# A change to a kernel

A Trainium2 kernel in raw Bass. Each change is traced through the code before it is run; then its result is given, and at the end why.

## The inputs

From the reference program:

~~~python
kernel_name = 'mk_hybrid_d1_jaxref_r8_9f4598'
~~~

The reference program's inputs, by name, type and shape:

~~~text
L0_attn_a_x: float32 [8, 512, 128]
L0_attn_a_W_attn: float32 [128, 384]
L0_attn_a_b_attn: float32 [384]
L0_attn_a_W_proj: float32 [128, 128]
L0_attn_a_b_proj: float32 [128]
L0_attn_b_WQ: float32 [128, 128]
L0_attn_b_WK: float32 [128, 128]
L0_attn_b_WV: float32 [128, 128]
L0_ffn_expert_sel: float32 [64, 128]
L0_ffn_keys: float32 [64, 128, 128]
L0_ffn_values: float32 [64, 128, 128]
~~~

## The kernel

This version passes the check below. Parts that the changes do not touch are left out, as marked.

~~~python
from contextlib import ExitStack
import concourse.bass as bass
from concourse import mybir
F32 = mybir.dt.float32
BF16 = mybir.dt.bfloat16
I32 = mybir.dt.int32
U32 = mybir.dt.uint32
ALU = mybir.AluOpType
ACT = mybir.ActivationFunctionType
AX = mybir.AxisListType
ENG = mybir.EngineType
P = 128
B, T, C = 8, 512, 128
TT = T // P
NT = B * TT
NH, HD = 16, 8
NP = NH // 2
NE, TOPK = 64, 4
ROWS = B * T * TOPK
HALF = B // 2
PAGES = 128
assert PAGES * P >= ROWS // 2 + NE * (P - 1)
G = 4
U = 6
# ... lines 25 to 33 left out
NEG = -1e30
# ... lines 35 to 49 left out
    for it in range(FIRST_IT, LAST_IT + 1):
        for _, _, name, off in JOBS:
# ... lines 52 to 58 left out
WIN = 192
# ... lines 60 to 65 left out
        before = sum(n for i in table for p, n in enumerate(table[i]) if (i, p) < (it, place))
        if it in table:
# ... lines 68 to 71 left out
def bank_numbers():
    n, out = [0] * 8, {}
    for it in range(-1, LAST_IT_B + 1):
        for bank, name, off in BJOBS:
            if there_is(name, it + off):
# ... lines 77 to 83 stand in the diff
def uses(n, u):
    return (n - u + U - 1) // U
def sent_count(layer, b):
# ... lines 87 to 90 left out
def e_bank(first, layer, half, n):
    return first + (n % 2 if e_depth(layer, half) == 2 else 0)
def slots():
# ... lines 94 to 100 stand in the diff
        def sb(name, shape, dt=F32):
            return ctx.enter_context(nc.sbuf_tensor(name, shape, dt))
        def sem(name):
            return ctx.enter_context(nc.semaphore(name))
        qd = nc.dram_tensor("q_parts", [2, NH, 64, T], BF16).ap()
        kd = nc.dram_tensor("k_parts", [2, NH, 64, T], BF16).ap()
# ... lines 107 to 109 left out
        x = sb("x_res", [P, NT, C])
        arena = sb("arena", [P, 26624])
# ... lines 112 to 118 stand in the diff
        yout = arena[:, 512 * U:1024 * U].rearrange("p (u n) -> p u n", u=G * U)
        xtt = arena[:, 6144:7168].rearrange("p (b n) -> p b n", b=2)
        ktile = arena[:, 7168:8192].rearrange("p (b n) -> p b n", b=2)
        hidt = arena[:, 8192:9216].rearrange("p (b n) -> p b n", b=2)
        band = arena[:, 9216:9504].bitcast(BF16).rearrange("p (t n) -> p t n", t=3)
        vaug = sb("v_aug", [P, 2, TT, NH, 32])
# ... lines 125 to 134 stand in the diff
        wb = sb("w_b", [P, 3 * C])
# ... lines 136 to 145 stand in the diff
        mv0 = sb("mv0", [P, TT, 2])
        rs0 = sb("rs0", [P, TT])
# ... lines 148 to 152 left out
        ropea = sb("rope_a", [P, 2, T])
        ropeb = sb("rope_b", [P, 2, T])
        parts = sb("parts", [P, 3, 2, T], BF16)
# ... lines 156 to 161 stand in the diff
        mt = sb("max_t", [32, 2, T], BF16)
        yrc = sb("y_recip", [P, NH])
        ytwo = sb("y_tok_and_t", [P, 2, T])
# ... lines 165 to 176 stand in the diff
        pages = sb("pages_held", [P, 2, NE])
        shift = sb("page_shift", [P, 2, NE])
# ... lines 179 to 183 left out
        first = sb("page_first", [P, NE])
        step2 = sb("shift_step", [P, NE])
# ... lines 186 to 191 stand in the diff
        owner4 = sb("owner_parts", [P, HALF])
        owner4b = sb("owner_wrap", [P, HALF])
        owner = sb("page_owner", [P, 1])
# ... lines 195 to 200 stand in the diff
        dest = sb("dest", [P, NT * TOPK], I32)
        tile_e = sb("tile_experts", [1, 2 * PAGES], I32)
# ... lines 203 to 217 left out
        ps = ctx.enter_context(nc.psum_tensor("ps", [P, 8, 512], F32))
        misc = ps[:, 7, :]
        miscb = ps[0:32, 7, :].bitcast(BF16)
        pv = ps[:, 6, :]
        in_x = sem("in_x")
        in_w = sem("in_w")
        consts = sem("consts")
        consts_v = sem("consts_v")
        rows_init = sem("rows_init")
        misc_ready = sem("misc_ready")
        misc_free = sem("misc_free")
# ... lines 229 to 234 stand in the diff
        pool_split = sem("pool_split")
        act_split = sem("act_split")
        parts_out = sem("parts_out")
        qk_landed = [sem(f"qk_landed{i}") for i in range(4)]
        s1_ready = sem("s1_ready")
        s1_free = sem("s1_free")
        mrow_seq = sem("mrow_seq")
        mrow_out = [sem(f"mrow_out{i}") for i in range(2)]
        mrow_landed = [sem(f"mrow_landed{i}") for i in range(4)]
        s2_ready = sem("s2_ready")
        exp_done = sem("exp_done")
        sel_done = sem("sel_done")
        pv_done = sem("pv_done")
        pv_evac = sem("pv_evac")
        yrc_done = sem("yrc_done")
# ... lines 250 to 255 stand in the diff
        sent = [[sem(f"sent{h}_{i}") for i in range(2)] for h in range(2)]
# ... lines 257 to 263 left out
        ew_in = sem("expert_weights_in")
# ... lines 265 to 277 left out
        sum_seq = sem("sum_seq")
# ... lines 279 to 286 stand in the diff
            return (it - 2, 0) if k == 7 else (it - 3, k + 1)
        def evacuated(name, b):
            bank, n = bjob[name, b]
# ... lines 290 to 301 left out
        block = ctx.enter_context(nc.Block())
        @block.sync
        def _(sp):
            sp.dma_start(x[:, 0:TT, :], x_d.rearrange("(t p) c -> p t c", p=P)[:, 0:TT, :]).then_inc(in_x, 16)
            for dst, src in ((w[:, :], w_d), (bcol[:, :], bcol_d), (trig_col[:, :], trig_col_d),
# ... lines 307 to 313 stand in the diff
            sp.wait_ge(consts_v, NCONSTV)
            for par in range(2):
                for d in (qd, kd):
                    sp.dma_start(d[par, :, 56:64, :], czero).then_inc(rows_init, 16)
                sp.dma_start(qd[par, :, 32:40, :], czero).then_inc(rows_init, 16)
                sp.dma_start(kd[par, :, 35:40, :], czero[0:80, :]).then_inc(rows_init, 16)
                sp.dma_start(kd[par, :, 32:35, :], cone).then_inc(rows_init, 16)
            def write_parts(b):
                par = b % 2
                sp.wait_ge(act_split, 4 * b + 4)
# ... lines 324 to 330 stand in the diff
                        if part is not None:
                            sp.dma_start(d[par, :, 8 * gi:8 * gi + 8, :], part[:, n, :]).then_inc(parts_out, 16)
            def load_parts(g):
                b, hf, s = g // 2, g % 2, g % 4
                sp.wait_ge(parts_out, 192 * (b + 1))
                sp.wait_ge(rows_init, 160)
                if g >= 4:
# ... lines 338 to 346 stand in the diff
                sp.wait_ge(misc_free, job[name] + 1)
                sp.dma_start(md[s], mt[:, g % 2, :]).then_inc(mrow_out[g % 2], 16)
                sp.wait_ge(mrow_out[g % 2], 16 * (g // 2 + 1))
                for hb in range(2):
                    sp.dma_start(qs[64 * hb + 32:64 * hb + 36, s, :, :],
                                 md[s].rearrange("(r h q) n -> h q r n", h=2, q=4)[hb]).then_inc(mrow_landed[s], 16)
            def expert_weights(dst, src, lo, hi):
                sp.dma_start(dst[:, C * lo:C * hi].rearrange("p (e n) -> p e n", e=hi - lo),
# ... lines 355 to 361 stand in the diff
                    max_rows(2 * it + 1)
# ... lines 363 to 371 left out
                if (it, k) == (5, 5):
# ... lines 373 to 378 stand in the diff
                for i in range(2):
                    sp.wait_ge(sent[half][i], sent_count(layer, HALF - 2 + i))
                if (layer, half) == (0, 0):
                    sp.wait_ge(pv_done, 4 * B)
# ... lines 383 to 403 left out
        def _(pe):
# ... lines 405 to 408 left out
            def scores_kq(pr, u):
                g, p = pr // 4, pr % 4
                s = g % 4
                if p == 0 and u == 0:
                    pe.wait_ge(mrow_landed[s], 32 * (g // 4 + 1))
                v = 5 * pr + u
                if v >= 3:
# ... lines 416 to 439 stand in the diff
                pe.wait_ge(sel_done, 2 * grp + 2)
# ... lines 441 to 446 stand in the diff
                        at = {0: 1024 * hb, 1: 1024 * hb + 512, 3: 1024 * hb + 896, 2: 2048 + 256 * hb}[j]
                        mm = pe.matmul(ps[32 * q:32 * q + 32, 6, P * j:T],
                                       vaug[:, b % 2, j, 4 * (grp % 4) + q, :],
                                       prob[:, grp % 2, q // 2, at:at + width], start=(j == 0), stop=(j == 3))
                mm.then_inc(pv_done, 1)
            def logits(bank):
                for t in range(TT):
                    mm = pe.matmul(bank[:, NE * t:NE * t + NE], ntt[:, P * t:P * t + P], esel[:, :], start=True, stop=True)
                return mm
            def ranks(bank, layer, b):
                pe.wait_ge(msum_done, B * layer + b + 1)
# ... lines 458 to 462 left out
                for t in range(TT):
                    mm = pe.matmul(bank[:, NE * TT:NE * TT + NE], onesb[:, :], msum[:, t, :], start=(t == 0), stop=(t == TT - 1))
                return mm
            def page_table(bank, layer, half):
                pe.wait_ge(own_seq, 5 * (2 * layer + half) + 5)
                return pe.matmul(bank[0:1, 0:PAGES], owner[:, :], ident[:, :], start=True, stop=True)
            def run(name, b):
# ... lines 470 to 476 stand in the diff
                    src = {"XT": xn0, "NT": xn1, "YT": ytok}[name]
                    if name != "YT":
                        pe.wait_ge(ln0 if name == "XT" else ln1, 13 * b + 13)
                    if name == "NT":
                        src = xn1[:, b % 2]
                    for t in range(TT):
                        mm = pe.transpose(misc[:, P * t:P * t + P], src[:, t, :], ident[:, :])
# ... lines 484 to 496 left out
                elif name == "LG":
                    mm = logits(misc)
                elif name == "RK":
                    mm = ranks(misc, 0, b)
                elif name == "TB":
                    mm = page_table(misc, 0, b // HALF)
                mm.then_inc(misc_ready, 1)
            def expert_step(layer, half, s):
                if s == 0:
                    pe.wait_ge(*table_made(layer, half))
# ... lines 507 to 513 stand in the diff
                def bank_wait(done, n):
# ... lines 515 to 526 left out
                if 1 <= s <= GROUPS:
# ... lines 528 to 532 left out
                    for i in range(G):
                        mm = pe.matmul(ps[:, e_bank(2, layer, half, n), P * i:P * i + P], ktile[:, v, P * i:P * i + P], xtt[:, v, P * i:P * i + P],
                                       start=True, stop=True)
                    mm.then_inc(h_ready, 1)
                if s >= 2:
# ... lines 538 to 541 left out
                    for i in range(G):
# ... lines 543 to 551 stand in the diff
                    if 0 <= pr < B * NP:
                        scores_kq(pr, u)
                    if 0 <= pr + NP < B * NP:
                        scores_qk(pr + NP, u)
                    if u == 0 and k % 2 and 0 <= pr - 3 < B * NP:
                        values((pr - 3) // 2)
                    for slot, unit, name, off in JOBS:
                        if (slot, unit) == (k, u) and there_is(name, it + off):
# ... lines 560 to 564 left out
            def attention_b(name, b):
                bank, n = bjob[name, b]
# ... lines 567 to 654 left out
        def _(act):
            def take(name, b):
                act.wait_ge(misc_ready, job[name, b] + 1)
            def fill(i):
# ... lines 659 to 662 left out
                act.dma_start(sorted_d[half][n * j:n * j + n, :].rearrange("(a p r) c -> p a (r c)", p=P, r=8),
                              zeros.unsqueeze(1).broadcast_to([P, n // (8 * P), 8 * C])).then_inc(filled[half], 16)
            def expert_step(layer, half, s):
                if s == 0:
# ... lines 667 to 673 stand in the diff
                    if n >= 2:
# ... lines 675 to 685 left out
            for it, k in slots():
                pr = 8 * it + k
                for u in range(5):
                    if 0 <= pr < B * NP:
                        grp, v = pr // 2, 5 * pr + u
                        if pr % 2 == 0 and u == 0 and grp >= 2:
                            act.wait_ge(pv_done, grp - 1)
                        act.wait_ge(s2_ready, v + 1)
                        nc.scalar.activation(prob[:, grp % 2, pr % 2, T * u:T * u + T], ps[:, v % 3, :], ACT.Exp,
                                             scale=SCALE_A).then_inc(exp_done, 1)
                    if u == 3 and k % 2 and 0 <= pr - 3 < B * NP:
                        grp = (pr - 3) // 2
                        b = grp // 4
                        act.wait_ge(pv_done, grp + 1)
# ... lines 700 to 702 left out
                    if (k, u) == (0, 1) and 0 <= it < B:
# ... lines 704 to 707 left out
                        nc.scalar.copy(mt[:, 1, :], miscb[:, 0:T]).then_inc(misc_free, 1)
# ... lines 709 to 714 stand in the diff
                    if (k, u) == (2, 2) and 0 <= it - 2 < B:
# ... lines 716 to 722 stand in the diff
                        b = it + 2
                        act.wait_ge(misc_free, job["K", b] + 1)
# ... lines 725 to 751 left out
            def attention_b(name, b):
# ... lines 753 to 768 left out
                elif name == "Q":
                    nc.scalar.copy(qt[b % 2], o).then_inc(free, 1)
                elif name == "V":
                    nc.scalar.copy(va[b % 2], o)
                    nc.scalar.copy(vb[b % 2][0:64, :], o[0:64, :]).then_inc(free, 1)
# ... lines 774 to 780 stand in the diff
                    if b:
                        bank, n = bjob["O", b - 1]
                        act.wait_ge(bank_ready[bank], n + 1)
# ... lines 784 to 813 left out
        def _(dve):
            def take(name, b):
                dve.wait_ge(misc_ready, job[name, b] + 1)
# ... lines 817 to 824 left out
            def ln_apply(src, mv, rs, dst, b, seq, rstd):
                dve.wait_ge(rstd, b + 1)
                for t in range(TT):
                    nc.vector.tensor_scalar(dst[:, t, :], src[:, t, :], mv[:, t, 0:1], rs[:, t:t + 1],
                                            ALU.subtract, ALU.mult).then_inc(seq, 1)
# ... lines 830 to 858 stand in the diff
                    at = 6 * n
# ... lines 860 to 864 left out
                    for m in range(2):
                        nc.vector.tensor_tensor(brot[:, m:m + 1], bcol[:, 2 * n + m:2 * n + m + 1], trig_col[:, m:m + 1],
                                                ALU.mult).then_inc(rotated, 1)
# ... lines 868 to 879 stand in the diff
                if i or b:
                    dve.wait_ge(misc_free, job[f"Y{i}", b])
                nc.vector.reciprocal(yrc[:, :], m[:, :, HD]).then_inc(yrc_done, 1)
                dve.wait_ge(yrc_done, 4 * b + i + 1)
# ... lines 884 to 904 stand in the diff
                                        iota_e[:, :].unsqueeze(1).broadcast_to([P, TT * TOPK, NE]),
                                        idxf[:, :, :].rearrange("p t s -> p (t s)").unsqueeze(2).broadcast_to([P, TT * TOPK, NE]),
# ... lines 907 to 917 stand in the diff
                taken = ends[:, h - 1, NE - 1:NE] if h else none_yet[:, 0:1]
                ranked = bank[:, 0:TT * NE].rearrange("p (t e) -> p t e", t=TT)
# ... lines 920 to 1002 left out
            def combine(layer, b):
                n = B * layer + b
                dve.wait_ge(yg_in[b % 2], 256 * (n // 2 + 1))
                for c in range(TOPK):
                    dve.wait_ge(combined, 16 * n + TT * c)
                    for t in range(TT):
                        xt = x[:, TT * b + t, :]
                        nc.vector.scalar_tensor_tensor(out=xt, in0=yg[:, b % 2, t, C * c:C * c + C],
                                                       scalar=top[:, TT * b + t, c:c + 1], in1=xt,
                                                       op0=ALU.mult, op1=ALU.add).then_inc(combined, 1)
            nc.vector.memset(czero, 0.0).then_inc(consts_v, 1)
            nc.vector.memset(cone, 1.0).then_inc(consts_v, 1)
# ... lines 1015 to 1031 stand in the diff
                        if pr % 4 == 3 and u == 4:
                            max_parts(pr // 4)
                    at = (k, u)
                    if at == (0, 2) and 0 <= last < B:
                        if last >= 2:
# ... lines 1037 to 1059 stand in the diff
                        take("RK", last)
                        positions(last, misc, misc_free, job["RK", last] + 1)
# ... lines 1062 to 1197 left out
                combine(1, b)
        @block.gpsimd
# ... lines 1200 to 1221 stand in the diff
                                     xn1[:, b % 2, n // TOPK, :], None).then_inc(sent[b // HALF][b % 2], 16)
            def gather(layer, b, lo=0, hi=TT * TOPK):
# ... lines 1224 to 1228 left out
                    pool.wait_ge(combined, 16 * (n - 1))
                for i in range(lo, hi):
# ... lines 1231 to 1237 stand in the diff
                    pool.wait_ge(ln1, 13 * (it - 2) + 9)
                    g.tensor_tensor(rs1[:, :], rs1[:, :], mhalf[:, :], ALU.pow).then_inc(rstd1, 1)
# ... lines 1240 to 1242 left out
                pr = 8 * it + k
# ... lines 1244 to 1321 left out
def kernel(**inputs):
# ... lines 1323 to 1326 left out
    swap = np.arange(C) ^ 1
    wa, ba = a["L0_attn_a_W_attn"], a["L0_attn_a_b_attn"]
    theta = (1.0 / np.float32(10000.0) ** (np.arange(0, HD, 2, dtype=np.float32) / np.float32(HD))).astype(np.float32)
    angle = (np.arange(C) // HD).astype(np.float32) * theta[(np.arange(C) % HD) // 2]
    sign = np.where(np.arange(C) % 2 == 0, -1.0, 1.0).astype(np.float32)
    trig = np.stack([np.cos(angle), np.sin(angle) * sign]).astype(np.float32)
# ... lines 1333 to 1340 stand in the diff
        "trig_col": trig.T,
        "wb": np.concatenate([a["L0_attn_b_WQ"], a["L0_attn_b_WK"], a["L0_attn_b_WV"]], axis=1),
# ... lines 1343 to 1353 left out
~~~

## The check

Each version is built for the chip and then run in the instruction-level simulator with its race detector on. The run must end, and the outputs must be finite and agree with the reference within bounds. A version can fail by a data race, a semaphore race, a deadlock, NaN or inf, wrong values, a read of memory that it has not written, or a refusal by the build. The simulator fills memory that was never written with NaN and refuses most reads of bytes that still belong to an earlier tile.

## Change 1, to the kernel above

~~~diff
--- before.py
+++ after.py
@@ -77,7 +77,8 @@
                 out[name, it + off] = bank, n[bank]
                 n[bank] += 1
     return out
-QK_UNITS = [[(0, 3, 0)], [(0, 0, 0), (0, 2, 128)], [(1, 3, 0)], [(1, 0, 0), (1, 2, 128)], [(0, 1, 0), (1, 1, 256)]]
+QK_UNITS = [[(1, 3, 0)], [(1, 2, 0), (1, 0, 384)], [(0, 3, 0)], [(0, 2, 0), (0, 0, 384)], [(0, 1, 0), (1, 1, 256)]]
+MASKED = [(384, 512), (256, 512), (384, 512), (256, 512), (128, 384)]
 KQ_UNITS = [[(0, 0, 0)], [(0, 1, 0), (0, 3, 384)], [(1, 0, 0)], [(1, 1, 0), (1, 3, 384)], [(0, 2, 0), (1, 2, 256)]]
 def group_number(layer, half, s):
     return GROUPS * (2 * layer + half) + s
@@ -94,7 +95,7 @@
     for it in range(FIRST_IT, LAST_IT + 1):
         for k in range(8):
             yield it, k
-def build(nc, x_d, w_d, bcol_d, bv_d, wproj_d, bproj_d, trig_row_d, trig_col_d, wqkv_b_d, esel_d, keys_d, values_d, out_d):
+def build(nc, x_d, w_d, bcol_d, wproj_d, bproj_d, trig_row_d, trig_col_d, wqkv_b_d, esel_d, keys_d, values_d, out_d):
     job = job_numbers()
     bjob = bank_numbers()
     with ExitStack() as ctx:
@@ -112,7 +113,7 @@
         prob = arena[:, 0:10240].rearrange("p (g r n) -> p g r n", g=2, r=2)
         zeros = arena[:, 10240:11264]
         qs = arena[:, 14336:18432].bitcast(BF16).rearrange("p (s r n) -> p s r n", s=4, r=4)
-        kz = arena[:, 18432:26624].bitcast(BF16).rearrange("p (s h r n) -> p s h r n", s=4, h=2, r=4)
+        kk = arena[:, 18432:22528].bitcast(BF16).rearrange("p (s r n) -> p s r n", s=4, r=4)
         vw = arena[:, 10240:18432]
         kw = arena[:, 18432:26624]
         xin = arena[:, 0:512 * U].rearrange("p (u n) -> p u n", u=G * U)
@@ -125,10 +126,9 @@
         yts = sb("y_heads", [P, 2, 4, T])
         w = sb("w_attn", [P, 5 * C])
         wqk = sb("w_qk", [P, 2, C])
-        bcol = sb("b_cols", [P, 4])
+        bcol = sb("b_cols", [P, 5])
         brot = sb("b_rotated", [P, 3])
         bqk = sb("b_qk", [P, 2])
-        bv = sb("b_v", [P, C])
         wproj = sb("w_proj", [P, C])
         bproj = sb("b_proj", [P, C])
         trig_col = sb("trig_col", [P, 2])
@@ -136,10 +136,10 @@
         esel = sb("expert_sel", [P, NE])
         ident = sb("ident", [P, P])
         identb = sb("identb", [P, P], BF16)
-        maskneg = sb("maskneg", [P, P], BF16)
+        maskneg = sb("maskneg", [P, 2, P], BF16)
         tri = sb("tri", [P, P], BF16)
         onesb = sb("onesb", [P, P], BF16)
-        iota_e = sb("iota_e", [P, NE])
+        iota_e = sb("iota_e", [P, NE], BF16)
         xn0 = sb("xn0", [P, TT, C])
         xn1 = sb("xn1", [P, 2, TT, C])
         st0 = sb("st0", [P, TT, 6])
@@ -156,6 +156,7 @@
         parth, partm, partl = (parts[:, i] for i in range(3))
         czero, cone = parth[:, 0, :], partm[0:48, 0, :]
         mx = sb("row_max", [P, TT, 8])
+        mblock = sb("block_max", [P, 8, TT])
         mneg = sb("row_neg", [P, TT, 8])
         mres = sb("row_rest", [P, TT, 8])
         mparts = sb("max_parts", [P, TT, 8, 4], BF16)
@@ -165,12 +166,14 @@
         ytok = ytwo[:, 0, :].rearrange("p (t c) -> p t c", t=TT)
         yt2 = ytwo[:, 1, :]
         wrot = ytok[:, 0:2, :]
+        bvrep = yt2[:, 2 * C:3 * C]
         trig_row = yt2[:, 0:2 * C].rearrange("p (a c) -> p a c", a=2)
         ntt = sb("xn1_t", [P, T])
         sg = sb("sigmoid", [P, TT, NE])
         top = sb("gates", [P, NT, 8])
         idx8 = sb("idx8", [P, TT, 8], U32)
-        idxf = sb("idxf", [P, TT, TOPK])
+        idxf = sb("idxf", [P, TT, TOPK], BF16)
+        best = sb("best_eight", [P, TT, 8])
         oh = sb("one_hot", [P, TT, TOPK, NE], BF16)
         msum = sb("chosen", [P, TT, NE], BF16)
         held = sb("rows_held", [P, 2, NE])
@@ -186,6 +189,7 @@
         moved = first
         room = sb("room_left", [P, NE])
         base1 = sb("base_old", [P, NE])
+        iota_f = room[:, :]
         none_yet = sb("none_yet", [P, NE])
         past = sb("past_room", [P, TT, NE])
         owned = past
@@ -195,6 +199,7 @@
         page_no = sb("page_no", [P, 1])
         ones_f = sb("ones_f", [P, NE])
         rpos = sb("rank_pos", [P, TT, NE])
+        two = rpos[:, :, :].rearrange("p t e -> p (t e)").bitcast(BF16).rearrange("p (t a e) -> p t a e", t=TT, a=2)
         prods = [v.rearrange("p (t s e) -> p t s e", t=TT, s=TOPK)
                  for v in (ropea[:, :, :].rearrange("p a n -> p (a n)"), ytwo[:, :, :].rearrange("p a n -> p (a n)"))]
         destf = sb("dest_f", [P, TT * TOPK])
@@ -229,6 +234,7 @@
         ln0 = sem("ln0")
         ln1 = sem("ln1")
         rotated = sem("rotated")
+        bias_ready = sem("bias_ready")
         rstd0 = sem("rstd0")
         rstd1 = sem("rstd1")
         xb_done = sem("xb_done")
@@ -250,6 +256,7 @@
         top_seq = sem("top_seq")
         oh_done = sem("oh_done")
         msum_done = sem("msum_done")
+        two_done = sem("two_done")
         pos_seq = sem("pos_seq")
         prod_done = sem("prod_done")
         dest_seq = sem("dest_seq")
@@ -279,8 +286,8 @@
         nrow_done = sem("nrow_done")
         expb_done = sem("expb_done")
         rinv_done = sem("rinv_done")
-        NCONST = 9
-        NCONSTV = 9
+        NCONST = 10
+        NCONSTV = 7
         NPOS = 16
         BANDS = 6
         def scatter_chunk(it, k):
@@ -307,7 +314,6 @@
                              (yt2[:, 0:2 * C], trig_row_d.unsqueeze(0).broadcast_to([P, 2 * C]))):
                 sp.dma_start(dst, src).then_inc(in_w, 16)
             sp.dma_start(x[:, TT:, :], x_d.rearrange("(t p) c -> p t c", p=P)[:, TT:, :]).then_inc(in_x, 16)
-            sp.dma_start(bv[:, :], bv_d.unsqueeze(0).broadcast_to([P, C])).then_inc(in_w, 16)
             sp.dma_start(bproj[:, :], bproj_d.unsqueeze(0).broadcast_to([P, C])).then_inc(in_w, 16)
             for dst, src in ((wproj[:, :], wproj_d), (wb[:, :], wqkv_b_d), (esel[:, :], esel_d)):
                 sp.dma_start(dst, src).then_inc(in_w, 16)
@@ -324,7 +330,7 @@
                 sp.wait_ge(pool_split, 4 * b + 4)
                 if b >= 2:
                     for g in (2 * b - 4, 2 * b - 3):
-                        sp.wait_ge(qk_landed[g % 4], 48 * (g // 4 + 1))
+                        sp.wait_ge(qk_landed[g % 4], 32 * (g // 4 + 1))
                 for d, n, groups in ((qd, 0, (parth, parth, parth, partm, None, partm, partl)),
                                      (kd, 1, (partl, partm, parth, parth, None, partm, parth))):
                     for gi, part in enumerate(groups):
@@ -338,9 +344,7 @@
                     sp.wait_ge(s2_ready, 20 * (g - 3))
                 hs = slice(8 * hf, 8 * hf + 8)
                 sp.dma_start(qs[:, s, :, :], qd[b % 2, hs].rearrange("(r h) q n -> (h q) r n", h=2)).then_inc(qk_landed[s], 16)
-                for hb in range(2):
-                    sp.dma_start(kz[64 * hb:64 * hb + 64, s, hb, :, :],
-                                 kd[b % 2, hs].rearrange("(r h) q n -> h q r n", h=2)[hb]).then_inc(qk_landed[s], 16)
+                sp.dma_start(kk[:, s, :, :], kd[b % 2, hs].rearrange("(r h) q n -> (h q) r n", h=2)).then_inc(qk_landed[s], 16)
             def max_rows(g):
                 name = ("MROW1" if g % 2 else "MROW0", g // 2)
                 s = g % 4
@@ -355,7 +359,7 @@
                              src[lo:hi].rearrange("e p n -> p e n")).then_inc(ew_in, 16)
             def freed_weights(s):
                 sp.wait_ge(s2_ready, 20 * (4 * B // 2 - 3 + s))
-                expert_weights(kw, keys_d, 16 * s, 16 * s + 16)
+                expert_weights(kw, keys_d, 8 * s, 8 * s + 8)
                 expert_weights(vw, values_d, 32 + 8 * s, 40 + 8 * s)
             for it, k in slots():
                 if k == 0 and 0 <= it < B:
@@ -373,6 +377,7 @@
                     for h in range(2):
                         sp.wait_ge(filled[h], 16 * FILLS // 2)
                     expert_weights(vw, values_d, 0, 32)
+                    expert_weights(kw, keys_d, 32, 64)
                 if k % 4 == 0 and 0 <= 2 * (it - 7) + k // 4 + 1 < 4:
                     freed_weights(2 * (it - 7) + k // 4 + 1)
             def expert_rows(layer, half):
@@ -416,24 +421,30 @@
                     pe.wait_ge(exp_done, v - 2)
                 for hb, j, at in KQ_UNITS[u]:
                     n = T - P * j
-                    mm = pe.matmul(ps[:, v % 3, at:at + n], kz[:, s, hb, p, P * j:P * j + P],
-                                   qs[:, s, p, P * j:T], start=True, stop=True)
+                    mm = pe.matmul(ps[:, v % 3, at:at + n], kk[64 * hb:64 * hb + 64, s, p, P * j:P * j + P],
+                                   qs[64 * hb:64 * hb + 64, s, p, P * j:T], start=True, stop=True)
                 mm.then_inc(s2_ready, 1)
             def scores_qk(pr, u):
                 g, p = pr // 4, pr % 4
                 s = g % 4
                 if p == 0 and u == 0:
-                    pe.wait_ge(qk_landed[s], 48 * (g // 4 + 1))
+                    pe.wait_ge(qk_landed[s], 32 * (g // 4 + 1))
                 parts = QK_UNITS[u]
                 n = 5 * pr + u
                 if n >= 3:
                     pe.wait_ge(s1_free, n - 2)
-                for hb, i, at in parts:
-                    m = P * (i + 1)
-                    pe.matmul(ps[:, 3 + n % 3, at:at + m], qs[:, s, p, P * i:P * i + P], kz[:, s, hb, p, 0:m],
-                              start=True, stop=False)
-                    mm = pe.matmul(ps[:, 3 + n % 3, at + m - P:at + m], identb[:, :], maskneg[:, :],
-                                   start=False, stop=True)
+                bank = ps[:, 3 + n % 3, :]
+                for order, (hb, i, at) in enumerate(parts):
+                    rows, first = slice(64 * hb, 64 * hb + 64), order == 0
+                    q = qs[rows, s, p, P * i:P * i + P]
+                    if (hb, i) == (1, 1):
+                        pe.matmul(bank[:, at:at + P], q, kk[rows, s, p, P:2 * P], start=first, stop=False)
+                        pe.matmul(bank[:, at + P:at + 2 * P], q, kk[rows, s, p, 0:P], start=False, stop=False)
+                    else:
+                        pe.matmul(bank[:, at:at + P * (i + 1)], q, kk[rows, s, p, 0:P * (i + 1)], start=first, stop=False)
+                lo, hi = MASKED[u]
+                mm = pe.matmul(bank[:, lo:hi], identb[:, :], maskneg[:, 0:(hi - lo) // P, :].rearrange("p a n -> p (a n)"),
+                               start=False, stop=True)
                 mm.then_inc(s1_ready, 1)
             def values(grp):
                 b = grp // 4
@@ -441,6 +452,8 @@
                 pe.wait_ge(misc_free, job["V", b] + 1)
                 if grp:
                     pe.wait_ge(pv_evac, grp)
+                else:
+                    pe.wait_ge(rotated, 14)
                 for j, width in ((0, 512), (1, 384), (2, 256), (3, 128)):
                     for q in range(4):
                         hb = q % 2
@@ -470,7 +483,7 @@
                 begin(name, b)
                 if name[:4] == "MROW":
                     g = 2 * b + (name == "MROW1")
-                    pe.wait_ge(mrow_seq, 5 * g + 5)
+                    pe.wait_ge(mrow_seq, 7 * g + 7)
                     for i in range(TT):
                         mm = pe.transpose(miscb[:, P * i:P * i + P], mparts[:, i, :, :].rearrange("p h s -> p (h s)"), identb[:, :])
                 elif name in ("XT", "NT", "YT"):
@@ -507,7 +520,7 @@
                     if (layer, half) == (0, 0):
                         pe.wait_ge(exp_done, 5 * B * NP)
                         pe.wait_ge(s1_free, 5 * B * NP)
-                        pe.wait_ge(ew_in, 16 * 9)
+                        pe.wait_ge(ew_in, 16 * 10)
                     if layer and e_depth(layer, half) == 2:
                         for i in (1, 3, 5):
                             pe.wait_ge(bank_free[i], max(n for k, n in bjob.values() if k == i) + 1)
@@ -543,9 +556,11 @@
                         mm = pe.matmul(ps[:, e_bank(4, layer, half, n), P * i:P * i + P], hidt[:, v, P * i:P * i + P], vw[:, bass.ds(cols[i], C)],
                                        start=True, stop=True)
                     mm.then_inc(y_ready, 1)
-            pe.wait_ge(in_w, 16 * 9)
+            pe.wait_ge(in_w, 16 * 8)
             pe.wait_ge(consts, NCONST)
             pe.wait_ge(consts_v, NCONSTV)
+            pe.wait_ge(rotated, 13)
+            pe.matmul(pv[:, 0:C], bvrep, wproj[:, :], start=True, stop=True).then_inc(bias_ready, 1)
             for it, k in slots():
                 pr = 8 * it + k
                 for u in range(5):
@@ -667,7 +682,7 @@
                     act.wait_ge(*table_made(layer, half))
                     if (layer, half) == (0, 0):
                         act.wait_ge(pv_done, 4 * B)
-                        act.wait_ge(ew_in, 16 * 9)
+                        act.wait_ge(ew_in, 16 * 10)
                 if s < GROUPS:
                     n = group_number(layer, half, s)
                     cols = [column_of(ENG.Activation, half, G * s + i) for i in range(G)]
@@ -709,6 +724,22 @@
                     if (k, u) == (0, 2) and 0 <= it + 2 < B:
                         take("XT", it + 2)
                         nc.scalar.copy(xnt[:, it % 2, 0:T], misc).then_inc(misc_free, 1)
+                    if (k, u) in ((1, 2), (1, 3)) and 0 <= it + 2 < B:
+                        b, n = it + 2, u - 2
+                        take("QK"[n], b)
+                        act.wait_ge(rotated, 12)
+                        if b:
+                            act.wait_ge(pool_split, 4 * b)
+                        if b >= 5:
+                            act.wait_ge(dest_seq, 2 * (b - 5) + 1)
+                        nc.scalar.activation(ropea[:, n, :], misc, ACT.Identity, bias=bqk[:, n:n + 1]).then_inc(misc_free, 1)
+                    if (k, u) == (3, 1) and 0 <= it + 1 < B:
+                        b = it + 1
+                        take("V", b)
+                        if b >= 2:
+                            act.wait_ge(pv_done, 4 * (b - 2) + 4)
+                        nc.scalar.copy(vaug[:, b % 2, :, :, 0:HD], misc.rearrange("p (t h d) -> p t h d", t=TT, h=NH)
+                                       ).then_inc(misc_free, 1)
                     if (k, u) == (1, 1) and 0 <= it - 2 < B:
                         take("NT", it - 2)
                         nc.scalar.copy(ntt[:, :], misc).then_inc(misc_free, 1)
@@ -716,7 +747,7 @@
                         b = it - 2
                         take("LG", b)
                         if b:
-                            act.wait_ge(top_seq, 11 * (b - 1) + 10)
+                            act.wait_ge(top_seq, 12 * (b - 1) + 9)
                         nc.scalar.activation(sg[:, :, :].rearrange("p t e -> p (t e)"), misc[:, 0:TT * NE], ACT.Exp,
                                              scale=-1.0).then_inc(misc_free, 1)
                     if (k, u) == (2, 3) and 0 <= it + 2 < B:
@@ -774,7 +805,7 @@
                 elif name == "VO":
                     nc.scalar.copy(vb[b % 2][64:65, :], o[64:65, :]).then_inc(free, 1)
                 elif name == "LG":
-                    act.wait_ge(top_seq, 11 * (B + b - 1) + 10)
+                    act.wait_ge(top_seq, 12 * (B + b - 1) + 9)
                     nc.scalar.activation(sg[:, :, :].rearrange("p t e -> p (t e)"), o[:, 0:TT * NE], ACT.Exp,
                                          scale=-1.0).then_inc(free, 1)
                 elif name[0] == "P":
@@ -830,29 +861,34 @@
             def maxima(pr, u):
                 p = pr % 4
                 if p == 0 and u == 0 and pr:
-                    dve.wait_ge(mrow_seq, 5 * (pr // 4 - 1) + 1)
+                    dve.wait_ge(mrow_seq, 7 * (pr // 4 - 1) + 3)
                 n = 5 * pr + u
+                bank = ps[:, 3 + n % 3, :]
                 dve.wait_ge(s1_ready, n + 1)
+                hb = QK_UNITS[u][0][0]
                 if u == 4:
-                    nc.vector.tensor_reduce(mx[:, 1, 2 * p:2 * p + 2], ps[:, 3 + n % 3, :].rearrange("p (h n) -> p h n", h=2),
-                                            AX.X, ALU.max).then_inc(s1_free, 1)
-                    return
-                for hb, i, at in QK_UNITS[u]:
-                    red = nc.vector.tensor_reduce(mx[:, i, 2 * p + hb:2 * p + hb + 1],
-                                                  ps[:, 3 + n % 3, at:at + P * (i + 1)], AX.X, ALU.max)
-                red.then_inc(s1_free, 1)
+                    out, src = mx[:, 1, 2 * p:2 * p + 2], bank.rearrange("p (h n) -> p h n", h=2)
+                elif u % 2:
+                    out, src = mblock[:, 2 * p + hb, :], bank.rearrange("p (i n) -> p i n", i=TT)
+                else:
+                    out, src = mx[:, 3, 2 * p + hb:2 * p + hb + 1], bank
+                nc.vector.tensor_reduce(out, src, AX.X, ALU.max).then_inc(s1_free, 1)
             def max_parts(g):
+                q = 7 * g
                 dve.wait_ge(s1_free, 20 * g + 20)
-                nc.vector.tensor_scalar(mneg[:, :, :], mx[:, :, :], -1.0, None, ALU.mult).then_inc(mrow_seq, 1)
-                dve.wait_ge(mrow_seq, 5 * g + 1)
+                nc.vector.tensor_reduce(mx[:, 2, :], mblock[:, :, 0:3], AX.X, ALU.max).then_inc(mrow_seq, 1)
+                nc.vector.tensor_scalar(mneg[:, 0, :], mblock[:, :, 3], -1.0, None, ALU.mult).then_inc(mrow_seq, 1)
+                dve.wait_ge(mrow_seq, q + 1)
+                nc.vector.tensor_scalar(mneg[:, 1:, :], mx[:, 1:, :], -1.0, None, ALU.mult).then_inc(mrow_seq, 1)
+                dve.wait_ge(mrow_seq, q + 3)
                 if g:
                     dve.wait_ge(misc_ready, job["MROW0" if g % 2 else "MROW1", (g - 1) // 2] + 1)
                 nc.vector.tensor_copy(mparts[:, :, :, 0], mneg[:, :, :]).then_inc(mrow_seq, 1)
-                dve.wait_ge(mrow_seq, 5 * g + 2)
+                dve.wait_ge(mrow_seq, q + 4)
                 nc.vector.tensor_tensor(mres[:, :, :], mneg[:, :, :], mparts[:, :, :, 0], ALU.subtract).then_inc(mrow_seq, 1)
-                dve.wait_ge(mrow_seq, 5 * g + 3)
+                dve.wait_ge(mrow_seq, q + 5)
                 nc.vector.tensor_copy(mparts[:, :, :, 1], mres[:, :, :]).then_inc(mrow_seq, 1)
-                dve.wait_ge(mrow_seq, 5 * g + 4)
+                dve.wait_ge(mrow_seq, q + 6)
                 nc.vector.tensor_tensor(mparts[:, :, :, 2], mres[:, :, :], mparts[:, :, :, 1], ALU.subtract).then_inc(mrow_seq, 1)
             def rotate_weights():
                 for n in range(2):
@@ -868,12 +904,9 @@
                     dve.wait_ge(rotated, at + 5)
                     nc.vector.tensor_tensor(bqk[:, n:n + 1], brot[:, 0:1], brot[:, 1:2], ALU.add).then_inc(rotated, 1)
                     dve.wait_ge(rotated, at + 6)
-            def add_bias(name, b):
-                n = "QK".index(name)
-                take(name, b)
-                if b:
-                    dve.wait_ge(pool_split, 4 * b)
-                nc.vector.tensor_scalar(ropea[:, n, :], misc, bqk[:, n:n + 1], None, ALU.add).then_inc(misc_free, 1)
+                nc.vector.tensor_copy(bvrep, bcol[:, 4:5].broadcast_to([P, P])).then_inc(rotated, 1)
+                dve.wait_ge(bias_ready, 1)
+                nc.vector.tensor_tensor(bproj[:, :], bproj[:, :], pv[:, 0:C], ALU.add).then_inc(rotated, 1)
             def head_outputs(i, b):
                 take(f"Y{i}", b)
                 m = misc.rearrange("p (h d) -> p h d", h=NH)
@@ -884,21 +917,22 @@
                 nc.vector.tensor_tensor(ytok[:, i, :].rearrange("p (h d) -> p h d", h=NH), m[:, :, 0:HD],
                                         yrc[:, :].unsqueeze(2).broadcast_to([P, NH, HD]), ALU.mult).then_inc(misc_free, 1)
             def choose(b, exp_done_sem, exp_done_n):
+                q = 12 * b
                 dve.wait_ge(exp_done_sem, exp_done_n)
                 if b:
-                    dve.wait_ge(top_seq, 11 * b)
-                nc.vector.tensor_scalar(sg[:, :, :], sg[:, :, :], 1.0, None, ALU.add).then_inc(top_seq, 1)
-                dve.wait_ge(top_seq, 11 * b + 1)
-                nc.vector.reciprocal(sg[:, :, :], sg[:, :, :]).then_inc(top_seq, 1)
-                dve.wait_ge(top_seq, 11 * b + 2)
+                    dve.wait_ge(top_seq, q)
+                nc.vector.tensor_scalar(sg[:, :, :], sg[:, :, :], -1.0, -1.0, ALU.mult, ALU.add).then_inc(top_seq, 1)
+                dve.wait_ge(top_seq, q + 1)
                 for t in range(TT):
-                    nc.vector.max(top[:, TT * (b % B) + t, :], sg[:, t, :]).then_inc(top_seq, 1)
+                    nc.vector.max(best[:, t, :], sg[:, t, :]).then_inc(top_seq, 1)
                 for t in range(TT):
-                    dve.wait_ge(top_seq, 11 * b + 3 + t)
-                    nc.vector.max_index(idx8[:, t, :], top[:, TT * (b % B) + t, :], sg[:, t, :]).then_inc(top_seq, 1)
-                dve.wait_ge(top_seq, 11 * b + 10)
+                    dve.wait_ge(top_seq, q + 2 + t)
+                    nc.vector.max_index(idx8[:, t, :], best[:, t, :], sg[:, t, :]).then_inc(top_seq, 1)
+                dve.wait_ge(top_seq, q + 9)
                 nc.vector.tensor_copy(idxf[:, :, :], idx8[:, :, 0:TOPK]).then_inc(top_seq, 1)
-                dve.wait_ge(top_seq, 11 * b + 11)
+                nc.vector.reciprocal(best[:, :, :], best[:, :, :]).then_inc(top_seq, 1)
+                dve.wait_ge(top_seq, q + 11)
+                nc.vector.tensor_scalar(top[:, TT * (b % B):TT * (b % B) + TT, :], best[:, :, :], -1.0, None, ALU.mult).then_inc(top_seq, 1)
                 if b:
                     dve.wait_ge(prod_done, b)
                 nc.vector.tensor_tensor(oh[:, :, :, :].rearrange("p t s e -> p (t s) e"),
@@ -907,11 +941,12 @@
                                         ALU.is_equal).then_inc(oh_done, 1)
             def chosen(b, rank_sem, rank_n):
                 dve.wait_ge(oh_done, b + 1)
-                if b:
-                    dve.wait_ge(rank_sem, rank_n)
                 with nc.allow_low_precision(reason="0 and 1 are exact"):
-                    nc.vector.tensor_reduce(msum[:, :, :], oh[:, :, :, :].rearrange("p t s e -> p t e s"), AX.X,
-                                            ALU.add).then_inc(msum_done, 1)
+                    nc.vector.tensor_tensor(two, oh[:, :, 0:2, :], oh[:, :, 2:4, :], ALU.add).then_inc(two_done, 1)
+                    if b:
+                        dve.wait_ge(rank_sem, rank_n)
+                    dve.wait_ge(two_done, b + 1)
+                    nc.vector.tensor_tensor(msum[:, :, :], two[:, :, 0, :], two[:, :, 1, :], ALU.add).then_inc(msum_done, 1)
             def positions(b, bank, free, free_n):
                 h, q, old = b % HALF, b % 2, (b + 1) % 2
                 held_old, pages_old, shift_old = (none_yet[:, :],) * 3 if h == 0 else (held[:, old, :], pages[:, old, :], shift[:, old, :])
@@ -1015,17 +1050,15 @@
             nc.vector.memset(mhalf[:, :], -0.5).then_inc(consts_v, 1)
             nc.vector.memset(none_yet[:, :], 0.0).then_inc(consts_v, 1)
             nc.vector.memset(mparts[:, :, :, 3], 0.0).then_inc(consts_v, 1)
-            nc.vector.memset(kz[64:128, :, 0, :, :], 0.0).then_inc(consts_v, 1)
-            nc.vector.memset(kz[0:64, :, 1, :, :], 0.0).then_inc(consts_v, 1)
             nc.vector.memset(vaug[:, :, :, :, HD + 1:32], 0.0).then_inc(consts_v, 1)
             nc.vector.memset(vaug[:, :, :, :, HD:HD + 1], 1.0).then_inc(consts_v, 1)
-            dve.wait_ge(in_w, 16 * 9)
+            dve.wait_ge(in_w, 16 * 8)
             dve.wait_ge(in_x, 32)
             dve.wait_ge(consts, NCONST)
             rotate_weights()
             for it, k in slots():
                 pr = 8 * it + k + NP
-                pre, post, last, nxt = it + 2, it - 1, it - 2, it + 3
+                post, last, nxt = it - 1, it - 2, it + 3
                 for u in range(5):
                     if 0 <= pr < B * NP:
                         maxima(pr, u)
@@ -1037,23 +1070,10 @@
                             h, i = (last - 2) // HALF, last % 2
                             dve.wait_ge(sent[h][i], sent_count(0, last - 2))
                         ln_apply(x[:, TT * last:TT * last + TT, :], mv1, rs1, xn1[:, last % 2], last, ln1, rstd1)
-                    if at == (1, 2) and 0 <= pre < B:
-                        add_bias("Q", pre)
-                    if at == (1, 3) and 0 <= pre < B:
-                        add_bias("K", pre)
                     if at == (2, 4) and 0 <= last < B:
                         choose(last, misc_free, job["LG", last] + 1)
                     if at == (3, 0) and 0 <= last < B:
                         chosen(last, misc_ready, job["RK", last - 1] + 1 if last else 0)
-                    if at == (3, 1) and 0 <= it + 1 < B:
-                        b = it + 1
-                        take("V", b)
-                        if b >= 2:
-                            dve.wait_ge(pv_done, 4 * (b - 2) + 4)
-                        nc.vector.tensor_tensor(
-                            vaug[:, b % 2, :, :, 0:HD], misc.rearrange("p (t h d) -> p t h d", t=TT, h=NH),
-                            bv[:, :].rearrange("p (h d) -> p h d", h=NH).unsqueeze(1).broadcast_to([P, TT, NH, HD]),
-                            ALU.add).then_inc(misc_free, 1)
                     if at in ((3, 3), (4, 3), (5, 1), (5, 3)) and 0 <= post < B:
                         head_outputs({(3, 3): 0, (4, 3): 1, (5, 1): 2, (5, 3): 3}[at], post)
                     if at == (4, 2) and 0 <= last < B:
@@ -1200,22 +1220,23 @@
         def _(pool):
             g = nc.gpsimd
             g.memset(ident[:, :], 0.0).then_inc(consts, 1)
-            g.memset(maskneg[:, :], 0.0).then_inc(consts, 1)
+            g.memset(maskneg[:, :, :], 0.0).then_inc(consts, 1)
             g.memset(onesb[:, :], 1.0).then_inc(consts, 1)
             g.memset(zeros, 0.0).then_inc(zeros_made, 1)
             g.memset(ones_f[:, :], 1.0).then_inc(consts, 1)
-            g.iota(iota_e[:, :], pattern=[[1, NE]], base=0, channel_multiplier=0,
+            g.iota(iota_f, pattern=[[1, NE]], base=0, channel_multiplier=0,
                    allow_small_or_imprecise_dtypes=True).then_inc(consts, 1)
             g.iota(page_no[:, :], pattern=[[1, 1]], base=0, channel_multiplier=1,
                    allow_small_or_imprecise_dtypes=True).then_inc(consts, 1)
             pool.wait_ge(consts, 6)
             g.affine_select(out=ident[:, :], in_=ident[:, :], compare_op=ALU.not_equal, fill=1.0, base=0,
                             pattern=[[-1, P]], channel_multiplier=1).then_inc(consts, 1)
-            g.affine_select(out=maskneg[:, :], in_=maskneg[:, :], compare_op=ALU.is_ge, fill=NEG, base=0,
-                            pattern=[[-1, P]], channel_multiplier=1)
+            g.affine_select(out=maskneg[:, :, :], in_=maskneg[:, :, :], compare_op=ALU.is_ge, fill=NEG, base=0,
+                            pattern=[[0, 2], [-1, P]], channel_multiplier=1)
+            g.tensor_copy(iota_e[:, :], iota_f).then_inc(consts, 1)
             g.affine_select(out=tri[:, :], in_=onesb[:, :], compare_op=ALU.is_gt, fill=0.0, base=0,
                             pattern=[[1, P]], channel_multiplier=-1).then_inc(consts, 1)
-            pool.wait_ge(consts, 7)
+            pool.wait_ge(consts, 8)
             g.tensor_copy(identb[:, :], ident[:, :]).then_inc(consts, 1)
             def scatter(b, n):
                 g.indirect_dma_start(sorted_d[b // HALF][:, :], bass.IndirectOffsetOnAxis(dest[:, 16 * b + n:16 * b + n + 1], 0),
@@ -1231,7 +1252,7 @@
                     c = i % TOPK
                     g.indirect_dma_start(yg[:, b % 2, i // TOPK, C * c:C * c + C], None, result_d[layer][b // HALF][:, :],
                                          bass.IndirectOffsetOnAxis(dest[:, 16 * b + i:16 * b + i + 1], 0)).then_inc(yg_in[b % 2], 16)
-            pool.wait_ge(in_w, 16 * 9)
+            pool.wait_ge(in_w, 16 * 8)
             pool.wait_ge(consts_v, NCONSTV)
             for it, k in slots():
                 if k == 0 and 0 <= it - 2 < B:
@@ -1333,8 +1354,7 @@
     arrays = {
         "x": a["L0_attn_a_x"].reshape(B * T, C),
         "w": np.concatenate([wa[:, 0:C], wa[:, 0:C][:, swap], wa[:, C:2 * C], wa[:, C:2 * C][:, swap], wa[:, 2 * C:]], axis=1),
-        "bcol": np.stack([ba[0:C], ba[0:C][swap], ba[C:2 * C], ba[C:2 * C][swap]], axis=1),
-        "bv": ba[2 * C:],
+        "bcol": np.stack([ba[0:C], ba[0:C][swap], ba[C:2 * C], ba[C:2 * C][swap], ba[2 * C:]], axis=1),
         "wproj": a["L0_attn_a_W_proj"],
         "bproj": a["L0_attn_a_b_proj"],
         "trig_row": trig.reshape(2 * C),
~~~

### Trace

1. Hunks in order.
- `QK_UNITS` is reordered with new offsets and `MASKED` is added (banks 3 to 5).
- `build` loses `bv_d`, and `kk` replaces `kz` in the arena.
- `bcol` has 5 columns, `bv` goes, `maskneg` has two blocks, and `iota_e` and `idxf` become BF16.
- New names are `mblock`, `bvrep`, `best`, `iota_f`, `two`, `bias_ready` and `two_done`.
- Constants: NCONST 10, NCONSTV 7, `in_w` 8 loads, `qk_landed` 32 per load, `ew_in` 10 loads.
- PE: K=64 scores, one mask matmul per unit, and a bias matmul in `pv`.
- ACT takes over Q, K and V from DVE.
- DVE: `maxima`, `max_parts`, `choose` and `chosen` are rewritten.
- Pool: constants. Host: `bcol` gains the V bias.

2. Constant counts. Pool increments `consts` for ident, maskneg, onesb, ones_f, iota_f and page_no, giving 6. Then come ident select 7, `iota_e` copy 8, tri 9 and identb 10, so NCONST = 10 agrees. The maskneg select has no increment, but it precedes the `iota_e` copy on Pool and everyone waits for 10. `iota_f` is `room`; it is written before `pool.wait_ge(consts, 6)` and read after it. DVE passes `consts` 10 before its slots, so any DVE write of `room` follows. `consts_v`: czero, cone, mhalf, none_yet, mparts and two for vaug make 7. `in_w`: w, bcol, trig_col, yt2, bproj and three more make 8.

3. Bias fold. Softmax weights sum to 1, so adding bv to V adds bv to y, which is bv·wproj after projection. `bvrep` holds bv[c] in every column of partition c. The matmul gives out[m,n] = Σ bv[c]·wproj[c,n] for every m, and this is added to a row-broadcast `bproj`. `rotate_weights` makes 12 increments, `bvrep` is 13, the sum 14. PE waits 13 and DVE waits `bias_ready`, so there is no cycle. `bvrep` sits at columns 256 to 383 of `yt2`, and trig_row uses 0 to 255. Could values(0) overwrite bank 6 during the DVE read? `pe.wait_ge(rotated, 14)` closes it. It also carries the `bproj` write into everything that follows from those values.

4. `kk` size and layout. It has 4·4·512 bf16 = 4096 words, 18432 to 22528. Partition 64·hb+q carries head hb, exactly as `qs` does. Two DMAs of 16 make 32, and all printed waits use 32. Do stale bytes enter? Rows 0 to 31 and 40 to 55 come from the parts, and 32 to 39 and 56 to 63 from czero/cone, so all 64 rows are written. The removed zero blocks are no longer read, since both operands are restricted to the same 64 rows.

5. Mask geometry.
- Unit 0 has (1,3), with diagonal 384:512.
- Unit 1 has (1,2), diagonal 256:384, and (1,0) at 384:512; mask 256:512 covers both.
- Units 2 and 3 mirror this.
- Unit 4 has (0,1) with diagonal 128:256. The swapped (1,1) puts key block 1 at 256:384, so 128:384 is right.

Two maskneg blocks are identical because the pattern step is 0.

6. Written bits. Unit 1: the first matmul starts and clears the whole bank, then sets 0:384. The second has start=False on clear columns 384:512 and overwrites. The mask then adds on set columns. Unit 4: 0:256 starts, 256:384 and 384:512 overwrite, and the mask adds on 128:384. No second start occurs in the bank, so no partial sum is lost.

7. Row tiles. Unit 4 writes one bank from rows 0:64 and then from rows 64:128 with no wait between. KQ unit 4 does likewise at columns 0:256 and 256:512. The Trainium skill's PSUM page says that different row tiles must not write one bank × quadrant at once, and that TensorE queue order does not prevent it. That is a real hazard on silicon. Whether the simulator's detector treats two TensorE writes in queue order as a conflict is not shown. This stays open as the main risk.

8. Maxima. Odd units reduce four blocks into `mblock[:, 2p+hb, 0:4]`; blocks 0 to 2 belong to i=2 and block 3 to i=0. Even units fill `mx[:,3]` and unit 4 fills `mx[:,1]` for heads 0 and 1. `max_parts` forms `mx[:,2]` from 0:3 and `mneg[:,0]` from block 3. `mx[:,0]` is never written; is it read? Only `mx[:, 1:, :]` is. Increments: reduce 1, mneg0 2, mneg rest 3, then 4, 5, 6, 7. PE waits 7g+7. The next group's first write waits 7(g)+3, which covers both readers of `mblock` and `mx`. For g=0, 3 and 7; for g=15, 108 and 112. They agree.

9. ACT takes Q and K. ropea was ordered against `prods[0]` by DVE's own waits before. Now for b = it+2, the last product before it is batch it-3 = b-5, and `act.wait_ge(dest_seq, 2 * (b - 5) + 1)` waits for it; at b=5 that is 1, at b=7 it is 5. The `dest_seq` increments and the waits in front of the product writes are left out. `pool_split` 4b holds the Pool readers, and `rotated` 12 covers `bqk`. An Identity activation from PSUM with a [P,1] bias is legal.

10. ACT takes V. For it+1 at (3,1) it waits `pv_done` 4(b-2)+4 = 4·it. PE issues that group, 4·it-1, at k=1, since (8it+1-3)//2 = 4it-1. Nothing at k=1 needs the V take, so no cycle appears. Columns 0:8 do not meet the memset columns, and PE waits `misc_free` for V. The take positions equal the former DVE ones, and both engines need the PE only up to the same unit. The JOBS list is left out.

11. `choose`. sg becomes -(1+e), and its max picks the largest sigmoid; reciprocal and negation restore 1/(1+e). Increments: 1, max 2 to 5, index 6 to 9, idxf 10, reciprocal 11, top 12. The index for t waits q+2+t, right. ACT's q+9 covers the last reader of sg. `best` is overwritten after q+9. The next choose waits 12b. `top` is followed on DVE by `oh`, whose `oh_done` is waited for in `chosen`. Indices up to 63 are exact in BF16.

12. `chosen`. `two` needs 4·2·64 = 512 bf16, exactly the 256 words of `rpos`. The previous batch's products are finished by `prod_done` b in `choose`. `two_done` b+1 precedes the read, and the next `rpos` write comes after RK, which follows `msum_done`. Sums are 0 or 1.

13. Expert weights. kw experts 32:64 occupy 22528:26624, which `kk` does not touch. `freed_weights(s)` loads 8 experts = 1024 words, exactly slot s of `kk`, after `s2_ready` 20(13+s), the end of group 12+s. s runs 0 to 3, so loads total 2+8 = 10. SBUF use shrinks slightly.

14. Weighing. All printed counts and layouts agree. The riskiest new access is the mixed row tiles in unit 4's bank, which no wait closes; it rests only on TensorE queue order. Next is ACT's write of ropea, held by the `dest_seq` wait. No certain fault is found, so the forecast is a pass, with a bank conflict or race as the main alternative.

Verdict before the run: it passes the check (chance of passing: 75 in 100).

### Result

The version failed with a data race.

~~~text
PsumBankConflict: PSUM bank conflict (core 0): PE WRITE(ps) and the earlier PE WRITE(ps) both use PSUM bank 4, partitions 0-31, and nothing orders them: the earlier instruction is PE instruction #22 and engine PE is only synchronized with PE instructions through #12. PSUM collision: two Tensor Engine matmuls from different row tiles (stationary operands at SBUF partitions 0 and 64, tiling mode 64x128) write the same PSUM bank quadrant (partitions 0-127 and 0-127) without ordering. The PE array runs different row tiles of one tiling mode concurrently; on trn2 this is NRT error 1004 (PSUM_COLLISION) at 4 or more fp32 columns per matmul and silently wrong sums at 1-2 columns.
Prior Instruction I-938 :  PE Matmult wait:S[s1_free]>=2 out=[dt.float32@ps_set+2048:[[4096, 128], [1, 256]]] in=[dt.bfloat16@arena_set+36864:[[53248, 64], [1, 256]], dt.bfloat16@arena_set+28800:[[53248, 64], [1, 128]]] start_tensor_calc=True stop_tensor_calc=False tile_size=(64, 128) tile_position=(0, 0) 
Current Instruction I-939 :  PE Matmult out=[dt.float32@ps_set+2304:[[4096, 128], [1, 128]]] in=[dt.bfloat16@arena_set+3444864:[[53248, 64], [1, 128]], dt.bfloat16@arena_set+3436672:[[53248, 64], [1, 128]]] start_tensor_calc=False stop_tensor_calc=False tile_size=(64, 128) tile_position=(64, 0) 
~~~

## Trying a fix

Step 7 found this: in `QK_UNITS[4]`, the `(0, 1)` matmul of I-938 uses stationary rows from partition 0 and the `(1, 1)` matmul of I-939 rows from 64, both into bank 4. `KQ_UNITS[4]` repeats the slip. Each needs a completion wait between its two tiles.

~~~diff
--- before.py
+++ after.py
@@ -249,4 +249,6 @@
         mrow_landed = [sem(f"mrow_landed{i}") for i in range(4)]
         s2_ready = sem("s2_ready")
+        qk_tile_done = sem("qk_tile_done")
+        kq_tile_done = sem("kq_tile_done")
         exp_done = sem("exp_done")
         sel_done = sem("sel_done")
@@ -422,6 +424,10 @@
                 for hb, j, at in KQ_UNITS[u]:
                     n = T - P * j
+                    if u == 4 and hb == 1:
+                        pe.wait_ge(kq_tile_done, pr + 1)
                     mm = pe.matmul(ps[:, v % 3, at:at + n], kk[64 * hb:64 * hb + 64, s, p, P * j:P * j + P],
                                    qs[64 * hb:64 * hb + 64, s, p, P * j:T], start=True, stop=True)
+                    if u == 4 and hb == 0:
+                        mm.then_inc(kq_tile_done, 1)
                 mm.then_inc(s2_ready, 1)
             def scores_qk(pr, u):
@@ -439,8 +445,11 @@
                     q = qs[rows, s, p, P * i:P * i + P]
                     if (hb, i) == (1, 1):
+                        pe.wait_ge(qk_tile_done, pr + 1)
                         pe.matmul(bank[:, at:at + P], q, kk[rows, s, p, P:2 * P], start=first, stop=False)
                         pe.matmul(bank[:, at + P:at + 2 * P], q, kk[rows, s, p, 0:P], start=False, stop=False)
                     else:
-                        pe.matmul(bank[:, at:at + P * (i + 1)], q, kk[rows, s, p, 0:P * (i + 1)], start=first, stop=False)
+                        mm = pe.matmul(bank[:, at:at + P * (i + 1)], q, kk[rows, s, p, 0:P * (i + 1)], start=first, stop=False)
+                        if u == 4:
+                            mm.then_inc(qk_tile_done, 1)
                 lo, hi = MASKED[u]
                 mm = pe.matmul(bank[:, lo:hi], identb[:, :], maskneg[:, 0:(hi - lo) // P, :].rearrange("p a n -> p (a n)"),
~~~

Each pair runs unit 4 once per direction, so the head 0 matmul brings its counter to `pr + 1` and the head 1 matmul starts only after that completion. Each wait names an earlier PE instruction, so no cycle arises. The score matmuls of units 0 to 3 use one row tile per unit and need nothing. Two more semaphores are taken, whose total is not printed. The ACT and DVE handovers and numerics beyond this early stop remain untested, which keeps the chance moderate. Chance of passing: 77 in 100.

The patched version passed the check.

The run confirms that with both waits the kernel passes the check; it was not run on a chip. The patch cures the fault: in each unit 4 the head 1 matmul now starts after the head 0 matmul has completed. It gives up the overlap of those two row tiles. The wait in `scores_kq` was not tested alone. Giving each bank blocks of a single `hb` would be another place to mend.

## Why change 1 failed

Step 7 and the try have the cause right. The rule that decides stands in the message and on the Trainium skill's PSUM page: different row tiles of one tiling mode may not write one bank × quadrant at the same time, and software must order them. Disjoint columns do not help.

The kernel before the change multiplied the full 128 partitions of zero-padded `kz`, so these matmuls had no separate row tiles. A chip would be harmed too: the page measured error 1004 at four or more fp32 columns.

The trace in hindsight. Step 7 found the place, "Unit 4 writes one bank from rows 0:64 and then from rows 64:128 with no wait between", and called it a real hazard. It then left open whether the detector would accept queue order, and step 14 ranked the hazard under a pass. The page had measured this very case, two TensorE writes from different row tiles, so the hazard deserved a forecast of failure. It occurs in every unit 4, beginning with pr = 0, so step 14's "No certain fault is found" was false.

Step 7 also named the same pattern in KQ unit 4, `(0, 2, 0), (1, 2, 256)`. The patched version has a wait there as well. Step 6 closed the written bits of unit 4 correctly, but bits and disjoint columns say nothing about collisions.

To carry over. When a change slices matmul operands to fewer than 128 partitions, list the start partitions of all matmuls that write each PSUM bank between waits. Two different row tiles of one tiling mode that write one bank and quadrant with no wait between them can collide despite queue order and disjoint columns.
